# A change to a kernel

A Trainium2 kernel in raw Bass. Each change is traced through the code before it is run; then its result is given, and at the end why.

## The inputs

From the reference program:

~~~python
kernel_name = 'mk_recurrent_d1_jaxref_r8_cde8a3'
_drawn_inputs = setup_inputs
def setup_inputs(seed: int=0):
    np.random.seed(seed)
    _w = jnp.asarray
    def _L0_attn_setup():
        import jax, jax.numpy as jnp
        import numpy as np
        H = 16
        HD = 64
        W = 128
        G = 32
        EPS = 1e-06
        NEG = -1e+30
        key = jax.random.key(seed)
        ks = jax.random.split(key, 7)
        B, S, D = (1, 1024, 128)
        inner = H * HD
        s = 0.02
        return {'x': jax.random.normal(ks[0], (B, S, D), jnp.float32), 'norm_w': jnp.ones((D,), jnp.float32), 'w_q': jax.random.normal(ks[1], (D, inner), jnp.float32) * s, 'w_k': jax.random.normal(ks[2], (D, inner), jnp.float32) * s, 'w_v': jax.random.normal(ks[3], (D, inner), jnp.float32) * s, 'w_out': jax.random.normal(ks[4], (inner, D), jnp.float32) * s, 'scorer_w': jax.random.normal(ks[5], (D, 1), jnp.float32) * s, 'scorer_b': jnp.zeros((1,), jnp.float32)}
    _L0_attn_in = _L0_attn_setup()
    def _L0_ffn_setup():
        import jax, jax.numpy as jnp
        import numpy as np
        B, S, H = (4, 256, 128)
        E, K = (8, 2)
        I_R, I_S = (4 * H, 8 * H)
        CAP_FACTOR = 1.25
        SCALE = 1.0
        key = jax.random.key(seed)
        ks = jax.random.split(key, 9)
        std = 0.02
        return {'x': jax.random.normal(ks[0], (B, S, H), jnp.float32), 'router_w': std * jax.random.normal(ks[1], (E, H), jnp.float32), 'rg': std * jax.random.normal(ks[2], (E, H, I_R), jnp.float32), 'ru': std * jax.random.normal(ks[3], (E, H, I_R), jnp.float32), 'rd': std * jax.random.normal(ks[4], (E, I_R, H), jnp.float32), 'sg': std * jax.random.normal(ks[5], (H, I_S), jnp.float32), 'su': std * jax.random.normal(ks[6], (H, I_S), jnp.float32), 'sd': std * jax.random.normal(ks[7], (I_S, H), jnp.float32)}
    _L0_ffn_in = _L0_ffn_setup()
    _d = {'L0_attn_x': _L0_attn_in['x'], 'L0_attn_norm_w': _L0_attn_in['norm_w'], 'L0_attn_w_q': _L0_attn_in['w_q'], 'L0_attn_w_k': _L0_attn_in['w_k'], 'L0_attn_w_v': _L0_attn_in['w_v'], 'L0_attn_w_out': _L0_attn_in['w_out'], 'L0_attn_scorer_w': _L0_attn_in['scorer_w'], 'L0_attn_scorer_b': _L0_attn_in['scorer_b'], 'L0_ffn_router_w': _L0_ffn_in['router_w'], 'L0_ffn_rg': _L0_ffn_in['rg'], 'L0_ffn_ru': _L0_ffn_in['ru'], 'L0_ffn_rd': _L0_ffn_in['rd'], 'L0_ffn_sg': _L0_ffn_in['sg'], 'L0_ffn_su': _L0_ffn_in['su'], 'L0_ffn_sd': _L0_ffn_in['sd']}
    _x0 = _d['L0_attn_x']
    _d['L0_attn_x'] = jax.random.normal(jax.random.fold_in(jax.random.key(seed), 1), (8, 512, 128), dtype=_x0.dtype)
    del _x0
    return _d
def setup_inputs(seed=0):
    import zlib
    import numpy as np
    out = dict(_drawn_inputs(seed))
    spreads = {'L0_attn_norm_w': (1.0, 0.6)}
    factors = {'L0_attn_w_q': 8.0,
     'L0_attn_w_k': 8.0,
     'L0_attn_w_v': 8.0,
     'L0_attn_w_out': 8.0,
     'L0_attn_scorer_w': 8.0,
     'L0_ffn_router_w': 8.0,
     'L0_ffn_rg': 8.0,
     'L0_ffn_ru': 8.0,
     'L0_ffn_rd': 8.0,
     'L0_ffn_sg': 6.82,
     'L0_ffn_su': 6.775,
     'L0_ffn_sd': 6.776}
    for name, (base, spread) in spreads.items():
        noise = np.random.default_rng([zlib.crc32(name.encode()), seed]).standard_normal(out[name].shape)
        drawn = base * np.exp(spread * noise) if base else spread * noise
        out[name] = jnp.asarray(drawn.astype(out[name].dtype))
    for name, factor in factors.items():
        out[name] = (out[name] * factor).astype(out[name].dtype)
    return out
~~~

## The kernel

This version passes the check below. Parts that the changes do not touch are left out, as marked.

~~~python
import concourse.bass as bass
from concourse import mybir
from contextlib import ExitStack
def recurrent_layer(nc, x, norm_w, w_q, w_k, w_v, w_out, scorer_w, scorer_b, router_wT,
                    rg, ru, rd, sg, su, sd, out):
    F32, BF16, U32 = mybir.dt.float32, mybir.dt.bfloat16, mybir.dt.uint32
    ALU, ACT, AX = mybir.AluOpType, mybir.ActivationFunctionType, mybir.AxisListType
    B, S, D = x.shape
    P = 128
    W = S // P
    T = B * S
    H, HD = w_q.shape[1] // 64, 64
    HG = 4
    G = H // HG
    NG = 32
    KEYS = P + NG
# ... lines 17 to 33 left out
    def wait(eng, s, value):
        if not isinstance(value, int) or value > 0:
            eng.wait_ge(s, value)
# ... lines 37 to 51 left out
    with ctx:
# ... lines 53 to 56 left out
        before = sb("before", [P, P], BF16)
# ... lines 58 to 68 left out
        xn_all = sb("xn_all", [P, B, W, D])
# ... lines 70 to 74 left out
        wo = sb("wo", [P, G, 2, D])
# ... lines 76 to 80 left out
        maskb = sb("maskb", [P, W, KEYS])
        bank = [ctx.enter_context(nc.psum_tensor(f"bank{i}", [P, 512], F32)) for i in range(8)]
# ... lines 83 to 95 left out
        def stage1(s1):
# ... lines 97 to 149 left out
            def _(sp):
# ... lines 151 to 169 left out
                for c in range(HG):
                    for f in range(2):
                        src = w_out.rearrange("(g j f q) d -> j f q g d", j=HG, f=2, q=32)[HOME[c], f]
                        sp.dma_start(wo[32 * c:32 * c + 32, :, f, :], src).then_inc(wout_loaded, DMA)
            @block.gpsimd
            def _(pool):
# ... lines 176 to 207 left out
                def norm_help(b):
# ... lines 209 to 214 left out
                    wait(pool, th_done, b * 1)
# ... lines 216 to 218 left out
                    pool.tensor_copy(xn_all[:, b, :, :], xn_st[:]).then_inc(xn_saved, 1)
                def scatter(b):
                    wait(pool, scattered, b * (2 * W * DMA))
                    pool.wait_ge(xn_saved, b * 1 + 1)
                    pool.tensor_copy(xn_sc[:], xn_all[:, b, :, :]).then_inc(xsc_ready, 1)
# ... lines 224 to 232 left out
                def body(b, last=False):
                    if not last:
# ... lines 235 to 241 left out
                body(B - 1, last=True)
            @block.vector
            def _(dve):
                ln = Chain(dve, lnc, 13)
                rt = Chain(dve, rtc, 11)
                def root(v, y, t):
                    ln.link(dve.tensor_tensor(t, y, y, ALU.mult))
                    ln.link(dve.tensor_tensor(t, t, v, ALU.mult))
                    ln.link(dve.tensor_scalar(t, t, -0.5, 1.5, ALU.mult, ALU.add))
                def ln_a(b):
# ... lines 252 to 260 left out
                    dve.tensor_scalar(var[:, 0, :], mv[:, :, 1], EPS_LN, None, ALU.add).then_inc(var_ready, 1)
                def ln_b(b):
# ... lines 263 to 268 left out
                    ln.link(dve.tensor_scalar(var[:, 0, :], t1[:, 1, :], EPS_ATT, None, ALU.add))
                    dve.tensor_scalar(var[:, 1, :], t1[:, 1, :], EPS_FFN, None, ALU.add).then_inc(var_ready, 1)
                def ln_c(b):
# ... lines 272 to 274 left out
                    wait(dve, xn_saved, b * 1)
                    ln.link(dve.tensor_tensor(r12[:], yv[:], t1[:], ALU.mult))
                    ln.done()
                def ln_d(b):
                    wait(dve, tx_done, b * 1)
# ... lines 280 to 283 left out
                def route_a(b):
# ... lines 285 to 289 left out
                    dve.tensor_scalar(score_all[:, b, :], sct[:], bias_s[:, 0:1], None, ALU.add)
# ... lines 291 to 303 left out
                    dve.tensor_tensor(msk[:], oh[:, 0, :, :], oh[:, 1, :, :], ALU.add).then_inc(mask_ready, 1)
                def route_b(b):
                    dve.wait_ge(pref_done, b * 1 + 1)
                    dve.tensor_tensor(pos[:], pref, carry[:].unsqueeze(1).to_broadcast([P, W, E]), ALU.add)
                    rt.link(dve.tensor_reduce(tsum[:], tot.rearrange("p w e -> p e w"), AX.X, ALU.add))
                    dve.tensor_tensor(carry[:], carry[:], tsum[:], ALU.add).then_inc(pref_read, 1)
# ... lines 310 to 313 left out
                    rt.link(dve.tensor_reduce(posk[:], ohp[:], AX.X, ALU.add))
                    dve.tensor_scalar(valid[:], posk[:], float(CAP), None, ALU.is_lt)
                    rt.link(dve.scalar_tensor_tensor(dest[:], ixf[:], float(CAP), posk[:], ALU.mult, ALU.add))
# ... lines 317 to 319 left out
                    wait(dve, scattered, b * (2 * W * DMA))
                    wait(dve, dest_saved, b * 1)
                    dve.tensor_tensor(dest_st[:], dest[:], trash[:], ALU.add).then_inc(dest_ready, 1)
                    rt.done()
                def product(b, j):
                    n = b * SB + j
                    dve.wait_ge(silu_done, n + 1)
                    wait(dve, dn_done, n - 1)
                    dve.tensor_tensor(acts[:, j % 2, :], sil[:, j % 2, :], up[j % 2][:], ALU.mult)\
                        .then_inc(act_ready, 1)
                def body(b, last=False):
# ... lines 331 to 333 left out
                    more = [] if last else [ln_a, ln_b, ln_c, ln_d]
# ... lines 335 to 350 left out
                body(B - 1, last=True)
            @block.scalar
            def _(act):
# ... lines 354 to 357 left out
                def body(b, first=False):
                    act.wait_ge(tx_done, b * 1 + 1)
                    wait(act, gu_done, b * SB)
                    act.activation(xnT[:], tx[0][:], ACT.Copy).then_inc(xnT_ready, 1)
                    if not first:
                        save_shared(b - 1)
                    for j in range(SB):
                        n = b * SB + j
                        act.wait_ge(gu_done, n + 1)
                        wait(act, act_ready, n - 1)
                        act.activation(sil[:, j % 2, :], gate[j % 2][:], ACT.Silu).then_inc(silu_done, 1)
                body(0, first=True)
# ... lines 370 to 373 left out
            def _(pe):
                def up_gate(b, j):
                    n = b * SB + j
                    wait(pe, silu_done, n - 1)
                    pe.matmul(gate[j % 2][:], wsg[:, j * P:(j + 1) * P], xnT[:], start=True, stop=True)
                    wait(pe, act_ready, n - 1)
                    pe.matmul(up[j % 2][:], wsu[:, j * P:(j + 1) * P], xnT[:], start=True, stop=True)\
                        .then_inc(gu_done, 1)
                def down_part(b, j):
                    pe.wait_ge(act_ready, b * SB + j + 1)
                    if j == 0:
                        wait(pe, ffn_saved, b * 1)
# ... lines 386 to 389 left out
                def body(b, first=False):
                    pe.wait_ge(xn_ready, b * 1 + 1)
                    wait(pe, xnT_ready, b * 1)
# ... lines 393 to 395 left out
                    if not first:
                        down_part(b - 1, SB - 1)
                    pe.wait_ge(h_ready, b * 1 + 1)
                    wait(pe, hT_saved, b * 1)
# ... lines 400 to 403 left out
                    wait(pe, pref_read, b * 1)
# ... lines 405 to 407 left out
                    if first:
# ... lines 409 to 421 left out
                body(0, first=True)
# ... lines 423 to 425 left out
        def stage2(s2):
# ... lines 427 to 471 left out
            def _(act):
# ... lines 473 to 477 left out
                def body(r, first=False):
                    for i in range(2):
                        e = r * 2 + i
                        for s in range(STEPS):
                            n = e * STEPS + s
                            act.wait_ge(egu_done, n + 1)
                            wait(act, eact_ready, n - 1)
                            act.activation(sile[:, s % 2, :], gate[s % 2][:, 0:HALF], ACT.Silu).then_inc(esilu_done, 1)
                            if s == 1 and not (first and i == 0):
                                save(e - 1, 1 - i, r - 1 + i)
                body(0, first=True)
# ... lines 489 to 492 left out
            def _(dve):
# ... lines 494 to 497 left out
                def body(r, last=False):
                    for i in range(2):
                        e = r * 2 + i
                        for s in range(STEPS):
# ... lines 502 to 504 left out
                            if s == 0:
                                wait(dve, edn_done, e - 1)
                            dve.tensor_tensor(acte[i][:, j, h * HALF:(h + 1) * HALF], sile[:, h, :], up[h][:, 0:HALF],
                                              ALU.mult).then_inc(eact_ready, 1)
                            if s == 0 and not (last and i == 1):
# ... lines 510 to 514 left out
                body(E // 2 - 1, last=True)
            @block.tensor
            def _(pe):
                def turn(e, i, r):
                    pe.wait_ge(xgr_loaded[i], r * DMA + DMA)
                    wait(pe, xgT_ready, e)
                    for s in range(CT):
                        t = pe.transpose(tb[s // 4][:, (s % 4) * P:(s % 4 + 1) * P], xgr[i][:, s, :], ident[:])
                    t.then_inc(xt_done, 1)
                def up_gate(e, i, s):
                    n = e * STEPS + s
                    j, h = s // 2, s % 2
                    wait(pe, esilu_done, n - 1)
                    pe.matmul(gate[h][:, 0:HALF], wge[i][:, j * P:(j + 1) * P], xgT[i][:, h * HALF:(h + 1) * HALF],
                              start=True, stop=True)
                    wait(pe, eact_ready, n - 1)
                    pe.matmul(up[h][:, 0:HALF], wue[i][:, j * P:(j + 1) * P], xgT[i][:, h * HALF:(h + 1) * HALF],
                              start=True, stop=True).then_inc(egu_done, 1)
                def down(e, i):
                    pe.wait_ge(eact_ready, e * STEPS + STEPS)
                    wait(pe, eo_saved, e)
# ... lines 536 to 540 left out
                def body(r, first=False, last=False):
                    for i in range(2):
                        e = r * 2 + i
                        pe.wait_ge(xgT_ready, e + 1)
                        if not first:
                            pe.wait_ge(w2_loaded[i], r * 3 * DMA)
                        for s in range(STEPS):
                            up_gate(e, i, s)
                            if s == 0:
                                if not (first and i == 0):
                                    down(e - 1, 1 - i)
                                if not (last and i == 1):
                                    turn(e + 1, 1 - i, r + i)
                pe.wait_ge(we_loaded, 6 * DMA)
                turn(0, 0, 0)
                body(0, first=True)
                with pe.Fori(1, E // 2 - 1) as r:
                    body(r)
                body(E // 2 - 1, last=True)
                down(E - 1, 1)
        def choose(s3, kg_all, vg_all, gm_all, wts):
            with ExitStack() as own_mem:
# ... lines 563 to 585 left out
                def _(pe):
# ... lines 587 to 596 left out
                    for f in range(2):
                        for c in range(4):
                            for w in range(W):
                                i = pe.matmul(bank[2][32 * c:32 * c + 32, f * D:(f + 1) * D],
                                              seln[:, 4 * f + c, w, :], xn_all[:, 4 * f + c, w, :],
# ... lines 602 to 636 left out
                def _(dve):
# ... lines 638 to 647 left out
                    dve.tensor_tensor_scan(sel8[:, 1, :], onesr[:], sel8[:, 0, :], 0.0, ALU.mult, ALU.add)\
                        .then_inc(sel_ready, 1)
                    dve.wait_ge(selc_done, 1)
                    ch.link(dve.tensor_copy(selc[:].rearrange("p a w b -> p (a w b)"), bank[1][:, 0:2 * W * B]))
                    cum = selc[:, 1, :, :].rearrange("p w b -> p b w").unsqueeze(3).to_broadcast([P, B, W, NG])
                    place = iota_g[:].unsqueeze(1).unsqueeze(1).to_broadcast([P, B, W, NG])
                    dve.tensor_tensor(selr[:], selc[:, 0, :, :].rearrange("p w b -> p b w"), r1_all[:], ALU.mult)
                    ch.link(dve.tensor_tensor(eqg[:], place, cum, ALU.is_equal))
                    dve.tensor_tensor(seln[:], eqg[:], selr[:].unsqueeze(3).to_broadcast([P, B, W, NG]), ALU.mult)\
                        .then_inc(seln_ready, 1)
                    ch.link(dve.tensor_tensor(gm_all[:], place, cum, ALU.is_gt))
                    ch.link(dve.tensor_scalar(gm_all[:], gm_all[:], NEG, None, ALU.mult))
                    dve.tensor_copy(maskb[:, :, P:KEYS], gm_all[:, 0, :, :])
                    dve.wait_ge(hgr_done, 1)
                    dve.tensor_copy(hgr[:].rearrange("p f d -> p (f d)"), bank[2][:, 0:2 * D]).then_inc(hgr_ready, 1)
                    dve.wait_ge(hgT_done, 1)
                    dve.tensor_scalar(hgT[:], bank[3][:, 0:2 * P], normw[:, 0:1], None, ALU.mult).then_inc(hgT_ready, 1)
                    dve.wait_ge(e2_ready, 1)
                    ch.link(dve.tensor_scalar(den[:], e2[:], 1.0, None, ALU.add))
                    ch.link(dve.reciprocal(den[:], den[:]))
                    ch.link(dve.tensor_tensor(e2[:], e2[:], den[:], ALU.mult))
                    dve.tensor_tensor(wts[:, :, 0, :], den[:], valid_all[:, :, 0, :], ALU.mult)
                    ch.link(dve.tensor_tensor(wts[:, :, 1, :], e2[:], valid_all[:, :, 1, :], ALU.mult))
                    dve.wait_ge(kg_done, 1)
                    for m in range(G):
                        i = dve.tensor_copy(kg_all[:, 2 * m:2 * m + 2, :, :].rearrange("p m b s -> p (m b s)"), bank[m][:])
                    ch.link(i)
        def stage3(s3):
            def sb(name, shape, dt=F32):
                return s3.enter_context(nc.sbuf_tensor(name, shape, dt))
            def sem(name):
                return s3.enter_context(nc.semaphore(name))
            kg_all = sb("kg_all", [P, 2 * G, B, NG])
            vg_all = sb("vg_all", [P, B, G, HD])
            gm_all = sb("gm_all", [P, B, W, NG])
            wts = sb("wts", [P, B, 2, W])
            choose(s3, kg_all, vg_all, gm_all, wts)
            hTs = sb("hTs", [D, S])
            qT = [sb(f"qT{i}", [P, 2, S]) for i in range(2)]
            kT = [sb(f"kT{i}", [P, 2, W, KEYS]) for i in range(2)]
            vv = [sb(f"vv{i}", [P, W, HG * HD]) for i in range(2)]
            vgbd = [sb(f"vgbd{i}", [P, 2, HG, 32]) for i in range(2)]
            sm = [sb(f"sm{i}", [P, HG, KEYS]) for i in range(2)]
            nmx = [sb(f"nmx{i}", [P, HG]) for i in range(2)]
            ssum = [sb(f"ssum{i}", [P, HG]) for i in range(2)]
            rec = [sb(f"rec{i}", [P, HG]) for i in range(2)]
            ex = [sb(f"ex{i}", [P, HG, KEYS]) for i in range(2)]
            prob = sb("prob", [P, W, HG, P])
            probg = sb("probg", [P, W, HG, NG])
            pT = sb("pT", [P, W, HG, P])
            pTg = sb("pTg", [P, S])
            oT = sb("oT", [P, G, 2, S])
            gd = sb("gd", [P, 2, W], U32)
            g_st = sb("g_st", [P, 2, W, D])
            ff = sb("ff", [P, W, D])
            ef = sb("ef", [P, W, D])
            ss = sb("ss", [P, W, D])
            x_fin = sb("x_fin", [P, W, D])
            o_fin = sb("o_fin", [P, W, D])
            sx, sy, pa, tb, ob = bank[0], bank[1], bank[2:4], bank[4:6], bank[6:8]
            USES = 6
            TURNS = W + 1
            a_done, a_evac, hts_ready, kg_ready, vgbd_ready = (sem(n) for n in
                ("a_done", "a_evac", "hts_ready", "kg_ready", "vgbd_ready"))
            sx_done, sy_done, sx_read, sy_read = (sem(n) for n in ("sx_done", "sy_done", "sx_read", "sy_read"))
            exp_done, rec_ready, prob_ready = (sem(n) for n in ("exp_done", "rec_ready", "prob_ready"))
            turn_done, turn_evac, pv_done, o_evac = (sem(n) for n in ("turn_done", "turn_evac", "pv_done", "o_evac"))
            out_done, out_read, mask_set = sem("out_done"), sem("out_read"), sem("mask_set")
            gd_ready, gathered, gw_ready = sem("gd_ready"), sem("gathered"), sem("gw_ready")
            ff_ready, ef_ready, fin_ready, out_stored = sem("ff_ready"), sem("ef_ready"), sem("fin_ready"), sem("out_stored")
            xf_loaded, fc = sem("xf_loaded"), sem("fc")
            block = s3.enter_context(nc.Block())
            @block.sync
            def _(sp):
                def finish(b):
                    sp.wait_ge(fin_ready, b * 1 + 1)
                    sp.dma_start(out_rows[b], o_fin[:]).then_inc(out_stored, DMA)
                sp.dma_start(x_fin[:], x_rows[0]).then_inc(xf_loaded, DMA)
                with sp.Fori(0, B - 1) as b:
                    finish(b)
                    sp.wait_ge(out_stored, b * DMA + DMA)
                    sp.dma_start(x_fin[:], x_rows[b + 1]).then_inc(xf_loaded, DMA)
                finish(B - 1)
# ... lines 731 to 741 stand in the diff
                            w_sb, blk = (wq, wk)[m // 2], 2 * g + m % 2
                            t = pe.matmul(o[:], w_sb[:, blk * P:(blk + 1) * P], hTs[:], start=True, stop=True)
                        else:
                            for w in range(2):
                                u = 2 * (m - 4) + w
# ... lines 747 to 776 stand in the diff
                                v0 = HOME[c] * HD + f * 32
# ... lines 778 to 786 stand in the diff
                            if u < W:
                                if c == 0:
                                    pe.wait_ge(prob_ready, i * W + u + 1)
                                src = prob[:, u, c, :]
                            else:
# ... lines 792 to 817 stand in the diff
                with pe.Fori(1, B - 1) as b:
                    for g in range(G):
# ... lines 820 to 827 stand in the diff
                def mask_scores(b, g, w):
                    n = (b * G + g) * W + w
                    wait(dve, exp_done, n - 1)
                    for o, c0, s_done, s_read in ((sx, 0, sx_done, sx_read), (sy, 2, sy_done, sy_read)):
                        dve.wait_ge(s_done, n + 1)
                        settle(dve)
                        for c in range(2):
                            t = dve.tensor_tensor_reduce(out=sm[w % 2][:, c0 + c, :], in0=o[:, c * KEYS:(c + 1) * KEYS],
                                                         in1=maskb[:, w, :], scale=-1.0, scalar=BIG, op0=ALU.add,
                                                         op1=ALU.min, accum_out=nmx[w % 2][:, c0 + c:c0 + c + 1])
                        t.then_inc(s_read, 1)
                def invert(b, g, w):
                    n = (b * G + g) * W + w
# ... lines 841 to 849 stand in the diff
                            t = dve.tensor_scalar(qT[par][:, m, :], o[:], float(HD) ** -0.5, None, ALU.mult)
                        elif m < 4:
                            t = dve.tensor_copy(kT[par][:, m - 2, :, 0:P], o[:].rearrange("p (w k) -> p w k", w=W))
                        else:
                            v = 2 * (m - 4)
                            t = dve.tensor_copy(vv[par][:, v:v + 2, :].rearrange("p w e -> p (w e)"), o[:])
                        t.then_inc(a_evac, 1)
                def join(b):
                    fin.round(b)
# ... lines 859 to 872 stand in the diff
                    dve.wait_ge(xf_loaded, b * DMA + DMA)
# ... lines 874 to 879 stand in the diff
                    mask_scores(b, g, 1)
# ... lines 881 to 900 stand in the diff
                    for g in range(G):
                        step(b, g)
                for g in range(G):
                    step(B - 1, g, last=True)
                join(B - 1)
                close(B - 1)
            @block.scalar
            def _(act):
                def exps(b, g, w):
                    i = b * G + g
                    n = i * W + w
                    act.wait_ge(sy_read, n + 1)
                    wait(act, rec_ready, n - 1)
                    wait(act, prob_ready, n - 1)
                    for c in range(HG):
                        t = act.activation(ex[w % 2][:, c, :], sm[w % 2][:, c, :], ACT.Exp, bias=nmx[w % 2][:, c:c + 1],
                                           scale=-1.0, accum_out=ssum[w % 2][:, c:c + 1])
                    t.then_inc(exp_done, 1)
                def save_values(b, g):
                    for f in range(2):
                        act.wait_ge(pv_done, (b * G + g) * 2 + f + 1)
                        act.activation(oT[:, g, f, :], ob[f][:], ACT.Copy).then_inc(o_evac, 1)
                def save_turned(b, g):
                    for u in range(TURNS):
                        act.wait_ge(turn_done, (b * G + g) * TURNS + u + 1)
                        o = tb[(g + u) % 2]
                        dst = pT[:, u, :, :].rearrange("p c q -> p (c q)") if u < W else pTg[:]
                        act.activation(dst, o[:], ACT.Copy).then_inc(turn_evac, 1)
                def sigmoid_part(b):
# ... lines 930 to 939 stand in the diff
                for g in range(G):
                    step(0, g, first=True)
                with act.Fori(1, B) as b:
                    for g in range(G):
                        step(b, g)
                save_values(B - 1, G - 1)
                sigmoid_part(B - 1)
            @block.gpsimd
            def _(pool):
                def own_rows(b):
                    wait(pool, a_done, b * (G * USES))
                    pool.tensor_copy(hTs[:], hT_all[:, b, :]).then_inc(hts_ready, 1)
                def global_keys(b, g):
                    i, par = b * G + g, g % 2
                    wait(pool, sy_done, (i - 1) * W)
                    pool.tensor_copy(kT[par][:, :, :, P:KEYS],
                                     kg_all[:, 2 * g:2 * g + 2, b, :].unsqueeze(2).to_broadcast([P, 2, W, NG]))\
                        .then_inc(kg_ready, 1)
                def global_values(b, g):
                    i, par = b * G + g, g % 2
                    wait(pool, pv_done, (i - 1) * 2)
                    v = vg_all[:, b, g, :].rearrange("p (f d) -> p f d", f=2)
                    pool.tensor_tensor(vgbd[par][:], v.unsqueeze(2).to_broadcast([P, 2, HG, 32]),
                                       own[:].unsqueeze(1).to_broadcast([P, 2, HG, 32]), ALU.mult).then_inc(vgbd_ready, 1)
                def divide(b, g, w):
                    n = (b * G + g) * W + w
                    pool.wait_ge(rec_ready, n + 1)
                    if w == 0:
                        wait(pool, turn_done, (b * G + g) * TURNS)
                    for dst, k0, k1 in ((prob, 0, P), (probg, P, KEYS)):
                        t = pool.tensor_tensor(dst[:, w, :, :], ex[w % 2][:, :, k0:k1],
                                               rec[w % 2][:].unsqueeze(2).to_broadcast([P, HG, k1 - k0]), ALU.mult)
                    t.then_inc(prob_ready, 1)
                picks = [(k, w) for w in range(W) for k in range(2)]
                def gather(b, some):
                    for k, w in some:
                        pool.indirect_dma_start(out=g_st[:, k, w, :], out_offset=None, in_=eo_dram,
                                                in_offset=bass.IndirectOffsetOnAxis(ap=gd[:, k, w:w + 1], axis=0))\
                            .then_inc(gathered, DMA)
                def step(b, g, last=False):
                    if g == G - 1 and not last:
                        own_rows(b + 1)
                    if not (last and g == G - 1):
                        ahead = (b if g < G - 1 else b + 1, (g + 1) % G)
                        global_keys(*ahead)
                    for w in range(W):
                        divide(b, g, w)
                    if not (last and g == G - 1):
                        global_values(*ahead)
                    if g == 1:
                        wait(pool, ff_ready, b * 1)
                        pool.tensor_copy(gd[:], dest_all[:, b, :, :]).then_inc(gd_ready, 1)
                        pool.wait_ge(gd_ready, b * 1 + 1)
                        settle(pool)
                    if g >= 1:
                        gather(b, picks[3 * (g - 1):3 * g])
                    if g == G - 1:
                        pool.wait_ge(gathered, (b + 1) * (2 * W * DMA))
                        pool.tensor_tensor(g_st[:].rearrange("p k w d -> p (k w) d"),
                                           g_st[:].rearrange("p k w d -> p (k w) d"),
                                           wts[:, b, :, :].rearrange("p k w -> p (k w)").unsqueeze(2)
                                           .to_broadcast([P, 2 * W, D]), ALU.mult).then_inc(gw_ready, 1)
                own_rows(0)
                global_keys(0, 0)
                global_values(0, 0)
                for g in range(G):
                    step(0, g)
                with pool.Fori(1, B - 1) as b:
                    for g in range(G):
                        step(b, g)
                for g in range(G):
                    step(B - 1, g, last=True)
        for stage in (stage1, stage2, stage3):
            with ExitStack() as s:
                stage(s)
def kernel(**inputs):
    import numpy as _np
    import concourse.bacc as _bacc
    from concourse import mybir as _mybir
    from concourse.bass_utils import run_bass_kernel_spmd as _run
# ... lines 1020 to 1033 left out
~~~

## The check

Each version is built for the chip and then run in the instruction-level simulator with its race detector on. The run must end, and the outputs must be finite and agree with the reference within bounds. A version can fail by a data race, a semaphore race, a deadlock, NaN or inf, wrong values, a read of memory that it has not written, or a refusal by the build. The simulator fills memory that was never written with NaN and refuses most reads of bytes that still belong to an earlier tile.

## Change 1, to the kernel above

~~~diff
--- before.py
+++ after.py
@@ -731,11 +731,11 @@
                 sp.wait_ge(out_stored, B * DMA)
             @block.tensor
             def _(pe):
-                def project(b, g):
-                    i, par = b * G + g, g % 2
-                    if g == 0:
+                def project(b, g, some):
+                    i = b * G + g
+                    if g == 0 and some[0] == 0:
                         pe.wait_ge(hts_ready, b * 1 + 1)
-                    for m in range(USES):
+                    for m in some:
                         wait(pe, a_evac, i * USES + m - 1)
                         o = pa[m % 2]
                         if m < 4:
@@ -747,30 +747,32 @@
                                 t = pe.matmul(o[:, w * 256:(w + 1) * 256], hTs[:, u * P:(u + 1) * P],
                                               wv[:, g * 256:(g + 1) * 256], start=True, stop=True)
                         t.then_inc(a_done, 1)
-                def scores(b, g):
+                def scores(b, g, w):
                     i, par = b * G + g, g % 2
-                    pe.wait_ge(a_evac, i * USES + 4)
-                    pe.wait_ge(kg_ready, i + 1)
-                    if g == 1:
-                        wait(pe, out_read, b * 2)
-                    for w in range(W):
-                        n = i * W + w
-                        for o, r0, s_done, s_read in ((sx, 0, sx_done, sx_read), (sy, 64, sy_done, sy_read)):
-                            wait(pe, s_read, n)
-                            for blk in range(2):
-                                t = pe.matmul(o[:, blk * KEYS:(blk + 1) * KEYS],
-                                              qT[par][r0:r0 + 64, blk, w * P:(w + 1) * P],
-                                              kT[par][r0:r0 + 64, blk, w, :], start=True, stop=True)
-                            t.then_inc(s_done, 1)
-                def values(b, g):
+                    if w == 0:
+                        pe.wait_ge(a_evac, i * USES + 4)
+                        pe.wait_ge(kg_ready, i + 1)
+                    n = i * W + w
+                    for o, r0, s_done, s_read in ((sx, 0, sx_done, sx_read), (sy, 64, sy_done, sy_read)):
+                        wait(pe, s_read, n)
+                        for blk in range(2):
+                            t = pe.matmul(o[:, blk * KEYS:(blk + 1) * KEYS],
+                                          qT[par][r0:r0 + 64, blk, w * P:(w + 1) * P],
+                                          kT[par][r0:r0 + 64, blk, w, :], start=True, stop=True)
+                        t.then_inc(s_done, 1)
+                def values_global(b, g):
                     i, par = b * G + g, g % 2
                     pe.wait_ge(turn_evac, i * TURNS + TURNS)
                     pe.wait_ge(vgbd_ready, i + 1)
-                    pe.wait_ge(a_evac, i * USES + USES)
+                    if g == 0:
+                        wait(pe, out_read, b * 1)
                     for f in range(2):
                         wait(pe, o_evac, i * 2 + f - 1)
                         pe.matmul(ob[f][:], vgbd[par][:, f, :, :].rearrange("p c d -> p (c d)"), pTg[:],
                                   start=True, stop=False, skip_group_check=True)
+                def values_local(b, g):
+                    i, par = b * G + g, g % 2
+                    pe.wait_ge(a_evac, i * USES + USES)
                     for f in range(2):
                         for w in range(W):
                             for c in range(HG):
@@ -778,9 +780,9 @@
                                 t = pe.matmul(ob[f][32 * c:32 * c + 32, w * P:(w + 1) * P], vv[par][:, w, v0:v0 + 32],
                                               pT[:, w, c, :], start=False, stop=(w == W - 1), skip_group_check=True)
                         t.then_inc(pv_done, 1)
-                def turn(b, g):
+                def turn(b, g, some):
                     i = b * G + g
-                    for u in range(TURNS):
+                    for u in some:
                         wait(pe, turn_evac, i * TURNS + u - 1)
                         o = tb[(g + u) % 2]
                         for c in range(4):
@@ -792,26 +794,39 @@
                                 src = probg[:, c, :, :].rearrange("p c s -> p (c s)")
                             t = pe.transpose(o[:, c * P:(c + 1) * P], src, ident[:])
                         t.then_inc(turn_done, 1)
-                def output(b):
+                def output(b, some):
                     pe.wait_ge(o_evac, b * (2 * G) + 2 * G)
-                    for o, s_read, w0 in ((sx, sx_read, 0), (sy, sy_read, 2)):
-                        pe.wait_ge(s_read, (b * G + G + 1) * W if not (isinstance(b, int) and b == B - 1) else B * G * W)
-                        for w in range(w0, w0 + 2):
-                            for g in range(G):
-                                for f in range(2):
-                                    t = pe.matmul(o[:, (w - w0) * D:(w - w0 + 1) * D], oT[:, g, f, w * P:(w + 1) * P],
-                                                  wo[:, g, f, :], start=(g + f == 0), stop=(g == G - 1 and f == 1))
+                    for w in some:
+                        for g in range(G):
+                            for f in range(2):
+                                t = pe.matmul(ob[0][:, w * D:(w + 1) * D], oT[:, g, f, w * P:(w + 1) * P],
+                                              wo[:, g, f, :], start=(g + f == 0), stop=(g == G - 1 and f == 1))
+                    if W - 1 in some:
                         t.then_inc(out_done, 1)
                 def step(b, g, first=False, last=False):
-                    scores(b, g)
-                    if not (first and g == 0):
-                        values(b if g else b - 1, (g - 1) % G)
-                    if not (last and g == G - 1):
-                        project(b if g < G - 1 else b + 1, (g + 1) % G)
-                    turn(b, g)
+                    before_it = None if first and g == 0 else (b if g else b - 1, (g - 1) % G)
+                    after_it = None if last and g == G - 1 else (b if g < G - 1 else b + 1, (g + 1) % G)
+                    scores(b, g, 0)
+                    if before_it:
+                        values_global(*before_it)
+                    scores(b, g, 1)
+                    if before_it:
+                        values_local(*before_it)
+                    scores(b, g, 2)
+                    if after_it:
+                        project(*after_it, (0, 1))
+                    scores(b, g, 3)
+                    if after_it:
+                        project(*after_it, (2, 3))
                     if g == 0 and not first:
-                        output(b - 1)
-                project(0, 0)
+                        output(b - 1, (0, 1))
+                    turn(b, g, (0, 1))
+                    if after_it:
+                        project(*after_it, (4, 5))
+                    if g == 0 and not first:
+                        output(b - 1, (2, 3))
+                    turn(b, g, (2, 3, 4))
+                project(0, 0, range(USES))
                 for g in range(G):
                     step(0, g, first=True)
                 pe.wait_ge(wout_loaded, 2 * HG * DMA)
@@ -820,8 +835,9 @@
                         step(b, g)
                 for g in range(G):
                     step(B - 1, g, last=True)
-                values(B - 1, G - 1)
-                output(B - 1)
+                values_global(B - 1, G - 1)
+                values_local(B - 1, G - 1)
+                output(B - 1, range(W))
             @block.vector
             def _(dve):
                 fin = Chain(dve, fc, 4)
@@ -841,9 +857,9 @@
                     dve.wait_ge(exp_done, n + 1)
                     wait(dve, prob_ready, n - 1)
                     dve.reciprocal(rec[w % 2][:], ssum[w % 2][:]).then_inc(rec_ready, 1)
-                def take(b, g):
+                def take(b, g, some):
                     i, par = b * G + g, g % 2
-                    for m in range(USES):
+                    for m in some:
                         dve.wait_ge(a_done, i * USES + m + 1)
                         o = pa[m % 2]
                         if m < 2:
@@ -859,14 +875,13 @@
                     dve.wait_ge(gw_ready, b * 1 + 1)
                     fin.link(dve.tensor_tensor(ff[:], g_st[:, 0, :, :], g_st[:, 1, :, :], ALU.add))
                     dve.tensor_tensor(ff[:], ff[:], ffn_all[:, b, :, :], ALU.add).then_inc(ff_ready, 1)
-                    for o, w0, n in ((sx, 0, 1), (sy, 2, 2)):
-                        dve.wait_ge(out_done, b * 2 + n)
-                        dve.tensor_tensor(ss[:, w0:w0 + 2, :], o[:, 0:2 * D].rearrange("p (w d) -> p w d", w=2),
-                                          xn_all[:, b, w0:w0 + 2, :], ALU.add).then_inc(out_read, 1)
+                    dve.wait_ge(out_done, b * 1 + 1)
+                    dve.tensor_tensor(ss[:], ob[0][:].rearrange("p (w d) -> p w d", w=W), xn_all[:, b, :, :], ALU.add)\
+                        .then_inc(out_read, 1)
                 def close(b):
                     dve.wait_ge(ef_ready, b * 1 + 1)
                     fin.link(dve.tensor_scalar(ef[:], ef[:], 1.0, None, ALU.add))
-                    dve.wait_ge(out_read, b * 2 + 2)
+                    dve.wait_ge(out_read, b * 1 + 1)
                     dve.tensor_tensor(ss[:], ss[:], ff[:], ALU.mult)
                     fin.link(dve.reciprocal(ef[:], ef[:]))
                     fin.link(dve.tensor_tensor(ss[:], ss[:], ef[:], ALU.mult))
@@ -874,6 +889,7 @@
                     dve.tensor_tensor(o_fin[:], ss[:], x_fin[:], ALU.add).then_inc(fin_ready, 1)
                     fin.done()
                 def step(b, g, first=False, last=False):
+                    after_it = None if last and g == G - 1 else (b if g < G - 1 else b + 1, (g + 1) % G)
                     if g == 0:
                         wait(dve, mask_set, b * 1)
                     mask_scores(b, g, 0)
@@ -881,20 +897,24 @@
                     invert(b, g, 0)
                     mask_scores(b, g, 2)
                     invert(b, g, 1)
+                    if after_it:
+                        take(*after_it, (0, 1))
                     mask_scores(b, g, 3)
                     if g == G - 1 and not last:
                         dve.wait_ge(sy_read, (b * G + g) * W + W)
                         dve.tensor_copy(maskb[:, :, P:KEYS], gm_all[:, b + 1, :, :]).then_inc(mask_set, 1)
                     invert(b, g, 2)
+                    if after_it:
+                        take(*after_it, (2, 3))
                     invert(b, g, 3)
-                    if not (last and g == G - 1):
-                        take(b if g < G - 1 else b + 1, (g + 1) % G)
+                    if after_it:
+                        take(*after_it, (4, 5))
                     if not first:
                         if g == 0:
                             join(b - 1)
                         if g == 1:
                             close(b - 1)
-                take(0, 0)
+                take(0, 0, range(USES))
                 for g in range(G):
                     step(0, g, first=True)
                 with dve.Fori(1, B - 1) as b:
@@ -930,10 +950,12 @@
                     act.wait_ge(ff_ready, b * 1 + 1)
                     act.activation(ef[:], ff[:], ACT.Exp, scale=-1.0).then_inc(ef_ready, 1)
                 def step(b, g, first=False):
-                    for w in range(W):
-                        exps(b, g, w)
+                    exps(b, g, 0)
+                    exps(b, g, 1)
                     if not (first and g == 0):
                         save_values(b if g else b - 1, (g - 1) % G)
+                    exps(b, g, 2)
+                    exps(b, g, 3)
                     save_turned(b, g)
                     if g == 0 and not first:
                         sigmoid_part(b - 1)
~~~

### Trace

1. The diff, in order.
 - PE `project` takes `some`; it touches pa (banks 2, 3), a_evac, a_done, hts_ready.
 - `scores` does one w per call; the `out_read` wait at g == 1 is removed (sx, sy, qT, kT).
 - `values` splits into `values_global` (turn_evac, vgbd_ready, new out_read wait at g == 0, o_evac) and `values_local` (a_evac, pv_done), both on ob, banks 6 and 7.
 - `turn` takes `some` (tb, banks 4 and 5).
 - `output` moves from sx/sy to `ob[0]`, drops its s_read waits, and raises out_done once a round.
 - PE `step` interleaves these pieces; the tail is adjusted.
 - DVE `take` takes `some`; `join` reads `ob[0]` once and raises out_read once; `close` waits for b + 1; `step` interleaves takes.
 - ACT `step` moves `save_values` between exps 1 and exps 2.

 Constants: B=8, W=4, G=4, KEYS=160, USES=6, TURNS=5; i = 4b + g.

2. Counts of out_done and out_read. `if W - 1 in some: t.then_inc(out_done, 1)` fires for (2,3) and for range(4), not for (0,1). Output(0) brings 1, output(7) brings 8. `join(b)` waits b+1 and adds one out_read; `close(b)` waits b+1. `values_global(b,0)` waits b. For b=1 that needs join(0), which DVE runs at the end of step(1,0). For b=0 the integer 0 is skipped. The last join meets out_done 8.

3. Can `output` overwrite ob[0] before ACT has copied it? For round b-1 it waits o_evac for 8(b-1)+8, which includes both saves of (b-1,3). For output(0) that is 8. No values matmul follows in the PE queue until step(b,1), so bank 6 belongs to output from there on.

4. Can the next values write destroy ob[0] before `join` reads it? The first such writer is `values_global(b,0)` with start=True in step(b,1). Its `wait(pe, out_read, b * 1)` stands before the f loop. DVE's read carries out_read, so this also keeps PE and DVE apart on bank 6. ACT next reads bank 6 only after a later pv_done. The suspicion ends at that wait.

5. Accumulation in ob[0]. Each w has eight matmuls, start only at g=f=0, into columns 128w..128w+127; 512 fp32 fill one bank exactly. The Trainium skill's PSUM page says a first_mm clears the bits of the whole bank but leaves data. Group w=0 is complete before w=1 starts, so nothing partial is lost. Between (0,1) and (2,3) PE writes only tb and pa, so columns 0..255 survive. For values, the starting matmuls write the whole of ob[f]; between them and the local part only sx and sy are written, so the bits remain set. The local matmuls use start=False and add.

6. Does `skip_group_check` on values leave an open group that the unmarked output matmuls meet? The global part has stop=False and the local part stops only at w=3, on 128 columns per quadrant. How a skipped group is booked is not printed; hardware-wise the stop flag has no effect and output's start clears the bank. No printed line shows a refusal.

7. Waits lost from `scores` and `output`. The s_read waits in output protected sx and sy, which it no longer touches. `scores` keeps `wait(pe, s_read, n)` per w. The g == 1 out_read wait protected sx from an unread output; that hazard is gone. Was oT protected by it? ACT writes oT for (b,0) after pv_done, raised by matmuls behind output(b-1) on PE; that skill's TensorE page says MATMULs start and complete in program order, so the pv_done count covers output's oT reads.

8. Buffers under the early takes. During step i, take(i+1) writes qT, kT and vv of parity (i+1)%2. The last readers of q and k are scores(i-1), ahead of project(i+1) on PE, whose a_done take awaits. vv was last read by values_local(i-1), issued before project(i+1, m=4). vv's first readers wait a_evac 6(i-1)+6 in `values_local`; q and k wait 6i+4 at w=0, and the later w follow on the same queue. For i=0, `take(0, 0, range(USES))` supplies all six.

9. pa banks: use m waits a_evac 6i+m-1, meaning the same bank's use m-2 is copied. For i=1: m=0 waits 5 (use 4 of i=0), m=1 waits 6, m=2 waits 7. hTs: `some[0] == 0` makes the first piece wait; pieces (2,3) and (4,5) follow in order. Pool overwrites hTs after a_done 24(b+1), all of round b.

10. Is there a cycle? Middle step i, with step i-1 done.
 - PE scores 0; values_global needs turn_evac 5i and o_evac from ACT step i-1, vgbd from Pool, no current DVE work except out_read from step(b,0)'s join.
 - DVE mask 0 frees scores 1; values_local runs; mask 1 frees scores 2; project(0,1) runs.
 - ACT exps 0 and 1 need mask 0 and 1 and old prob_ready; save_values needs pv_done, already possible.
 - DVE invert 0, mask 2, invert 1, take(0,1): of this step's DVE work project(0,1) needs only mask 1's s_read, so take cannot block it.
 - PE scores 3 needs mask 2; project(2,3) needs a_evac 6(i+1)+1 and +2, from take(0,1).
 - mask 3, exps 2, invert 2, take(2,3); exps 3, invert 3.
 - take(4,5) waits on project(4,5), which sits behind output(0,1) (o_evac, already raised mid-step by ACT) and turn(0,1).
 - turn 0 and 1 need turn_evac up to 5i and Pool divides 0 and 1; nothing needs save_turned(i).
 - turn 2 needs turn_evac 5i+1 from ACT after exps 3, which needs inverts and masks before take(4,5).

 No return edge appears.

11. Join's place. DVE join(b-1) at the end of step(b,0) waits gw_ready b, from Pool's end of step(b-1,3), and out_done b from output(2,3), issued before turn 2. PE in step(b,1) has issued scores 0 before waiting out_read. ACT sigmoid_part(b-1) follows ff_ready; close follows at step(b,1). Pool's gathers at g=1 wait ff_ready b. The order is acyclic.

12. First and last trips. In step(0,0) `before_it` is None and output is skipped. wout_loaded is awaited before any output. In step(7,3) `after_it` is None on PE and DVE, and a_done ends at 192 on both sides. The tail runs global, local, output(7); ACT's last save_values supplies o_evac 64.

13. Remaining reuse. pT and pTg are rewritten only after turn_done 5i+1, behind values_local(i-1) on PE. tb parity g+u equals 5i+u parity, unchanged by splitting. prob and probg still wait turn_done 5i. `join`'s add has one PSUM operand, one SBUF operand and shape [128,4,128] on all three; ss is rewritten behind join's first `fin.link`, whose body is left out, in the same place as before.

14. Weighing. No data, semaphore or ordering fault was found. The riskiest new access is output's write to ob[0], closed before by o_evac 8(b-1)+8 and after by `wait(pe, out_read, b * 1)`. What stays open is the group bookkeeping on ob[0]. The forecast is that the version passes.

Verdict before the run: it passes the check (chance of passing: 86 in 100).

### Result

The version passed the check.

## Why change 1 passed

A near version failed with a data race:

~~~text
PsumBankConflict: PSUM bank conflict (core 0): PE WRITE(bank6) and the earlier DVE READ(bank6) both use PSUM bank 6, partitions 0-31, and nothing orders them: the earlier instruction is DVE instruction #827 and engine PE is only synchronized with DVE instructions through #822.
Prior Instruction I-4153 : DVE TensorTensor out=[dt.float32@ss_set:[[512, 128], [1, 512]]] in=[dt.float32@bank6_set:[[512, 128], [1, 512]], dt.float32@xn_all_set:R[DVE_tmp_4154][[4096, 128], [1, 512]]] op=AluOpType.add  update:S[out_read]++1
[cut]
~~~

From that version to this one:

~~~diff
--- before.py
+++ after.py
@@ -765,6 +765,6 @@
                     pe.wait_ge(turn_evac, i * TURNS + TURNS)
                     pe.wait_ge(vgbd_ready, i + 1)
-                    if g == 1:
-                        wait(pe, out_read, b)
+                    if g == 0:
+                        wait(pe, out_read, b * 1)
                     for f in range(2):
                         wait(pe, o_evac, i * 2 + f - 1)
~~~

The weakest place is bank 6 after `output` moves there. `join(b-1)` reads `ob[0]` on DVE at the end of step(b,0). The next PE writer is `values_global(b, 0)`, called in step(b,1) with `start=True`. Its o_evac wait follows only ACT's saves. The old sx/sy path had an out_read wait in `scores`; that wait is removed. What orders PE after the DVE read is `if g == 0: wait(pe, out_read, b * 1)`: `join(b-1)` raises out_read to b as its add completes.

The near version had this wait under `if g == 1`, with the same value b, so it first stood in `values_global(b, 1)`, in step(b,2). The write in step(b,1) was then free. The message names the pair: PE WRITE(bank6) against DVE's add, which reads bank6 and updates `S[out_read]++1`, "nothing orders them". PE was synchronized only through #822, before the read #827. The two versions differ only in that guard and in writing the value as `b * 1` instead of `b`.

The deciding rule, that two engines must not access one bank and quadrant unordered, comes from the message and the Trainium skill's PSUM page. The earlier side is safe too: `output` waits o_evac for both saves of the last group.

On a chip. No chip run of this version is shown, and a pass in the simulator leaves that open.

The trace in hindsight. The forecast was right. Step 4 decided it: it names `values_global(b,0)` in step(b,1) as the first writer after the join and finds the out_read wait before its loop; step 2's count of b for that wait agrees with the code. Step 6 rested on the unprinted bookkeeping for groups marked `skip_group_check`; the pass settles that the builder and simulator accept it. Step 13 leaned on the left-out body of `fin.link`, and the pass shows no fault there. The cycle search in step 10 is confirmed by the run ending.

To carry over. When a result moves to a PSUM bank shared with another product, find the first later call that writes that bank, with its group index, and check that a wait that covers the reader's access stands in that call or earlier on the same queue, and not one group later.
